# A change to a kernel

A Trainium2 kernel in Tile. Each change is traced through the code before it is run; then its result is given, and at the end why.

## The inputs

The reference program's inputs, by name, type and shape:

~~~text
x: float32 [32, 128, 512]
cond_1024: float32 [32, 512]
L0_cond_ln_g: float32 [512]
L0_cond_ln_b: float32 [512]
L0_cond_Wg: float32 [512, 512]
L0_cond_bg: float32 [512]
L0_cond_Wb: float32 [512, 512]
L0_cond_bb: float32 [512]
L0_cond_Wqkv: float32 [1536, 512]
L0_cond_bqkv: float32 [1536]
L0_cond_Wp: float32 [512, 512]
L0_cond_bp: float32 [512]
L0_cond_W1: float32 [2048, 512]
L0_cond_b1: float32 [2048]
L0_cond_W2: float32 [512, 2048]
L0_cond_b2: float32 [512]
L1_cond_norm1_w: float32 [512]
L1_cond_film1_w: float32 [512, 1024]
L1_cond_film1_b: float32 [1024]
L1_cond_q_w: float32 [512, 512]
L1_cond_q_b: float32 [512]
L1_cond_k_w: float32 [512, 512]
L1_cond_k_b: float32 [512]
L1_cond_v_w: float32 [512, 512]
L1_cond_v_b: float32 [512]
L1_cond_proj_w: float32 [512, 512]
L1_cond_proj_b: float32 [512]
L1_cond_norm2_w: float32 [512]
L1_cond_film2_w: float32 [512, 1024]
L1_cond_film2_b: float32 [1024]
L1_cond_mlp_w1: float32 [512, 2048]
L1_cond_mlp_b1: float32 [2048]
L1_cond_mlp_w2: float32 [2048, 512]
L1_cond_mlp_b2: float32 [512]
~~~

## The kernel

This version passes the check below.

~~~python
from contextlib import ExitStack
import concourse.bass as bass
import concourse.tile as tile
from concourse import mybir
from concourse.bass import ts
from concourse.masks import make_identity
from concourse._compat import with_exitstack
FP = mybir.dt.float32
FR = mybir.dt.float32r
HP = mybir.dt.float16
BF = mybir.dt.bfloat16
AF = mybir.ActivationFunctionType
ALU = mybir.AluOpType
AX = mybir.AxisListType
B, N, D = 32, 128, 512
P = 128
KC = D // P
HEADS, HD = 16, 32
F = 4 * D
FC = F // P
G = 4
NG = B // G
EPS_LN = 1e-5
EPS_RMS = 1e-6
ISD = float(D) ** -0.5
C_BQ0, C_BK0, C_BV0, C_BK1, C_BV1, C_B1 = range(0, 24, 4)
NCOLS = C_B1 + FC
(R_BG, R_LNG, R_LNB, R_BB, R_SC1, R_SH1, R_N1, R_SC2, R_SH2, R_N2,
 R_BP0, R_BP1, R_B2, R_BQ1) = range(14)
E_SHIFT = 11 * 0.6931471805599453
PARTS = ((0, 0), (0, 1), (1, 0))
@with_exitstack
def cond_seq_kernel(ctx: ExitStack, tc, x, condT, wcond, w0, w1, wk1, wm1, wm2, cols, rows, out):
    nc = tc.nc
    ctx.enter_context(nc.allow_non_contiguous_dma(reason="broadcast rows"))
    const = ctx.enter_context(tc.tile_pool(name="const", bufs=1))
    big = ctx.enter_context(tc.tile_pool(name="big", bufs=20))
    dp = ctx.enter_context(tc.tile_pool(name="dp", bufs=5))
    pp = ctx.enter_context(tc.tile_pool(name="pp", bufs=8))
    lp = ctx.enter_context(tc.tile_pool(name="lp", bufs=7))
    sm = ctx.enter_context(tc.tile_pool(name="sm", bufs=4))
    dram = ctx.enter_context(tc.tile_pool(name="dram", bufs=1, space=bass.MemoryType.DRAM))
    ps_mm = ctx.enter_context(tc.tile_pool(name="ps_mm", bufs=2, space=bass.MemoryType.PSUM))
    ps_s = ctx.enter_context(tc.tile_pool(name="ps_s", bufs=2, space=bass.MemoryType.PSUM))
    ps_e = ctx.enter_context(tc.tile_pool(name="ps_e", bufs=4, space=bass.MemoryType.PSUM))
    def mm_tile(name):
        return ps_mm.tile([P, D], FP, tag="mm", name=name)
    def s_tile(name):
        return ps_s.tile([P, D], FP, tag="s", name=name)
    def e_bank(name):
        return ps_e.tile([P, D], FP, tag="e", name=name)
    def w_tile(name, dt=FR, shape=(P, KC, D)):
        return big.tile(list(shape), dt, tag="w", name=name)
    def d_tile(name, dt=FR, shape=(P, 2, D)):
        return dp.tile(list(shape), dt, tag="d", name=name)
    def p_tile(name, dt=FP, shape=(P, D)):
        return pp.tile(list(shape), dt, tag="p", name=name)
    def l_tile(name):
        return lp.tile([P, D], FP, tag="l", name=name)
    def r_tile(name):
        return const.tile([P, D], FP, tag="row", bufs=3, name=name)
    def chunks(t, n=KC):
        return t.rearrange("p (c f) -> p c f", c=n)
    def load(t, src):
        nc.sync.dma_start(out=t, in_=src)
        return t
    def row_of(r, n=P, make=p_tile):
        t = make(f"row{r}")
        load(t[:n], rows[r].partition_broadcast(n))
        return t
    ident = const.tile([P, P], FP, name="ident")
    make_identity(nc, ident)
    neghalf = const.tile([P, 1], FP, name="neghalf")
    nc.gpsimd.memset(neghalf, -0.5)
    col = load(const.tile([P, NCOLS], FP, name="col"), cols)
    cT = load(const.tile([P, KC, B], FP, name="cT"), condT)
    def colb(name, o):
        t = p_tile(name, shape=(P, KC, P))
        nc.vector.tensor_copy(t, col[:, o : o + KC, None].to_broadcast([P, KC, P]))
        return t
    def split_sb(pair, sl, src, eng=None):
        hi, lo = (t[sl] for t in pair)
        nc.vector.tensor_copy(hi, src)
        (eng or nc.gpsimd).tensor_tensor(lo, src, hi.bitcast(FP), ALU.subtract)
    def split_ps(pair, sl, ps):
        hi, lo = (t[sl] for t in pair)
        nc.scalar.copy(hi, ps)
        nc.vector.tensor_tensor(lo, ps, hi.bitcast(FP), ALU.subtract)
    def w_pair(name):
        return w_tile(f"{name}h"), w_tile(f"{name}l")
    def d_pair(name):
        t = d_tile(name)
        return t[:, 0], t[:, 1]
    def load_split(name, src):
        pair = w_pair(name)
        for k in range(KC):
            st = load(p_tile(f"{name}s{k}"), src[:, k])
            split_sb(pair, (slice(None), k), st, nc.vector if k % 2 else nc.gpsimd)
        return pair
    def split_w(name, raw):
        pair = w_pair(name)
        for k in range(KC):
            hi, lo = (t[:, k] for t in pair)
            nc.scalar.copy(hi, raw[:, k])
            nc.gpsimd.tensor_tensor(lo, raw[:, k], hi.bitcast(FP), ALU.subtract)
        return pair
    def sub(pair, *sl):
        return tuple(t[(slice(None), *sl)] for t in pair)
    def mm3(make, terms, done=None):
        calls = [(a[pa], b[pb]) for a, b in terms for pa, pb in PARTS]
        n = len(calls)
        st = {}
        def call(j):
            if j == 0:
                st["ps"] = make()
            nc.tensor.matmul(st["ps"], *calls[j], start=(j == 0), stop=(j == n - 1))
            if j == n - 1 and done:
                done(st["ps"])
        return [lambda j=j: call(j) for j in range(n)]
    def blocks(stream, n):
        def block(j):
            for call in stream[j : j + n]:
                call()
        return [lambda j=j: block(j) for j in range(0, len(stream), n)]
    def run(*streams):
        order = sorted(
            ((j + 0.5) / len(s), i, j) for i, s in enumerate(streams) for j in range(len(s))
        )
        for _, i, j in order:
            streams[i][j]()
    mod = [dram.tile([B, D], FP, name=f"mod{j}") for j in range(6)]
    def cond_product(j, wc):
        ps = mm_tile(f"psc{j}")
        for k in range(KC):
            nc.tensor.matmul(ps[:B], cT[:, k, :], wc[:, k], start=(k == 0), stop=(k == KC - 1))
        return ps[:B]
    def cond_l0(wg, wb, bg, lng, lnb, bb):
        a = p_tile("ca")[:B]
        ps = cond_product(0, wg)
        nc.vector.tensor_tensor(bg, ps, bg, ALU.add)
        nc.vector.tensor_tensor(a, bg, lng, ALU.mult)
        nc.sync.dma_start(out=mod[0], in_=a)
        nc.vector.tensor_tensor(lnb, bg, lnb, ALU.mult)
        nc.vector.tensor_tensor(lnb, lnb, bb, ALU.add)
        ps = cond_product(1, wb)
        nc.vector.tensor_tensor(lnb, ps, lnb, ALU.add)
        nc.sync.dma_start(out=mod[1], in_=lnb)
        pairs = [tuple(t[:B] for t in d_pair(f"cs{j}")) for j in range(2)]
        for pair, t in zip(pairs, (a, lnb)):
            split_sb(pair, (slice(None),), t, nc.vector)
        return pairs
    def cond_w(j):
        return load(w_tile(f"wc{j}", FP), wcond[:, j])
    def cond_scale(i, r_sc, r_n, wc):
        a = p_tile(f"ca{i}")[:B]
        ps = cond_product(2 + 2 * i, wc)
        nc.vector.scalar_tensor_tensor(a, ps, 1.0, row_of(r_sc, B)[:B], ALU.add, ALU.add)
        nc.vector.tensor_tensor(a, a, row_of(r_n, B)[:B], ALU.mult)
        nc.sync.dma_start(out=mod[2 + 2 * i], in_=a)
    def cond_shift(i, r_sh, wc):
        b = p_tile(f"cb{i}")[:B]
        ps = cond_product(3 + 2 * i, wc)
        nc.vector.tensor_tensor(b, ps, row_of(r_sh, B)[:B], ALU.add)
        nc.sync.dma_start(out=mod[3 + 2 * i], in_=b)
    def mod_tile(j, b):
        return load(l_tile(f"mod{j}_{b}"), mod[j][b].partition_broadcast(P))
    xs = [[x[ts(b, P), :] for b in range(B)]]
    for n in range(2):
        xs.append([dram.tile([P, D], FP, name=f"xs{n}_{b}") for b in range(B)])
    mods = {}
    def mod_group(layer, b):
        g, i = divmod(b, G)
        if i == 0:
            mods[layer, g] = [
                load(
                    w_tile(f"mods{layer}_{g}_{j}", FP, (P, G, D)),
                    mod[2 * layer + j][g * G : (g + 1) * G]
                    .rearrange("b d -> (b d)")
                    .partition_broadcast(P),
                )
                for j in range(2)
            ]
        return [t[:, i] for t in mods[layer, g]]
    def load_x(layer, b, tag="x"):
        return load(l_tile(f"{tag}{layer}_{b}"), xs[layer][b])
    def stats_of(name, t, kind):
        st = sm.tile([P, 6], FP, tag="st", name=f"st{name}")
        nc.vector.bn_stats(st, t)
        mv = sm.tile([P, 2], FP, tag="mv", name=f"mv{name}")
        nc.vector.bn_aggr(mv, st)
        v = sm.tile([P, 1], FP, tag="v", name=f"v{name}")
        if kind == "ln":
            nc.vector.tensor_scalar(v, mv[:, 1:2], EPS_LN, None, ALU.add)
        else:
            nc.vector.scalar_tensor_tensor(
                v, mv[:, 0:1], mv[:, 0:1], mv[:, 1:2], ALU.mult, ALU.add
            )
            nc.vector.tensor_scalar(v, v, EPS_RMS, None, ALU.add)
        r = sm.tile([P, 1], FP, tag="r", name=f"r{name}")
        nc.gpsimd.tensor_tensor(r, v, neghalf, ALU.pow)
        return mv[:, 0:1], r
    hs = {}
    def spread(rows_of, b, sel):
        ps = e_bank(f"spread{b}")
        for j, t in enumerate(rows_of):
            nc.tensor.matmul(ps, sel[:, b], t, start=(j == 0), stop=(j == 1))
        return ps
    def prep(layer, b, X=None, modulation=None):
        g, i = divmod(b, G)
        name = f"n{layer}_{b}"
        if i == 0:
            hs[layer, g] = (
                w_pair(name),
                w_tile(f"{name}f", FP) if layer == 1 else None,
                sm.tile([P, G], FP, tag="us", name=f"us{name}") if layer == 1 else None,
            )
        pair, full, us = hs[layer, g]
        X = load_x(layer, b) if X is None else X
        m, r = stats_of(name, X, "rms" if layer else "ln")
        sc, sh = modulation or (
            mod_group(layer, b)
            if layer == 1
            else (mod_tile(2 * layer, b), mod_tile(2 * layer + 1, b))
        )
        h = p_tile(f"h{name}")
        if layer == 0:
            nc.vector.scalar_tensor_tensor(h, X, m, sc, ALU.subtract, ALU.mult)
            nc.vector.scalar_tensor_tensor(h, h, r, sh, ALU.mult, ALU.add)
        else:
            nc.vector.scalar_tensor_tensor(h, X, r, sc, ALU.mult, ALU.mult)
            (nc.gpsimd if layer == 1 else nc.vector).tensor_tensor(h, h, sh, ALU.add)
        if layer == 1:
            nc.vector.scalar_tensor_tensor(
                X, h, 1.0, wu, ALU.mult, ALU.mult, accum_out=us[:, i : i + 1]
            )
        def rest():
            ps = s_tile(f"pst{name}")
            for c in range(KC):
                nc.tensor.transpose(ps[:, ts(c, P)], h[:, ts(c, P)], ident)
            sl = (slice(None), slice(None), ts(i, P))
            if layer == 1:
                hi, lo = (t[sl] for t in pair)
                nc.scalar.copy(full[sl], chunks(ps))
                nc.scalar.copy(hi, chunks(ps))
                nc.gpsimd.tensor_tensor(lo, full[sl], hi.bitcast(FP), ALU.subtract)
            else:
                split_ps(pair, sl, chunks(ps))
        return rest
    row0 = r_tile("row0")
    wu = r_tile("wu")
    row1 = r_tile("row1")
    W0 = {}
    qk, vs, es, os_ = {}, {}, {}, {}
    def l0_row():
        bvb = colb("bvb0", C_BV0)
        pair = d_pair("bvb0s")
        split_sb(pair, (slice(None),), bvb.rearrange("p c f -> p (c f)"))
        bp = row_of(R_BP0)
        def done(ps):
            nc.vector.scalar_tensor_tensor(row0, ps, ISD, bp, ALU.mult, ALU.add)
        run(mm3(
            lambda: mm_tile("psrow0"),
            [(sub(pair, ts(k, P)), sub(W0["p"], k)) for k in range(KC)],
            done,
        ))
    def values0(b):
        g, i = divmod(b, G)
        hT = hs[0, g][0]
        def done(ps):
            if b % 2 == 0:
                vs[b] = w_tile(f"v{b}", BF, (P, 2, HEADS, 3, HD))
            v = vs[b // 2 * 2][:, b % 2]
            psv = ps.rearrange("p (h d) -> p h d", h=HEADS)
            nc.scalar.copy(v[:, :, 0], psv)
            r = p_tile(f"vr{b}")
            rv = r.rearrange("p (h d) -> p h d", h=HEADS)
            nc.vector.tensor_tensor(rv, psv, v[:, :, 0], ALU.subtract)
            nc.scalar.copy(v[:, :, 1], rv)
            nc.gpsimd.tensor_tensor(v[:, :, 2], rv, v[:, :, 1], ALU.subtract)
        return mm3(
            lambda: mm_tile(f"psv{b}"),
            [(sub(hT, k, ts(i, P)), sub(W0["v"], k)) for k in range(KC)],
            done,
        )
    def qk0(s):
        g, c = divmod(s, KC)
        hT = hs[0, g][0]
        qk[s] = d_tile(f"qk{s}", FP)
        calls = []
        for a, (nm, bias) in enumerate((("q", C_BQ0), ("k", C_BK0))):
            def done(ps, a=a, bias=bias):
                nc.scalar.activation(
                    qk[s][:, a], ps, AF.Identity, bias=col[:, bias + c : bias + c + 1], scale=1.0
                )
            calls += mm3(
                lambda nm=nm: mm_tile(f"ps{nm}{s}"),
                [(sub(W0[nm], k, ts(c, P)), sub(hT, k)) for k in range(KC)],
                done,
            )
        return calls
    def energies(s):
        banks = [e_bank(f"pse{s}_{r}") for r in range(4)]
        es[s] = banks
        q, k = qk[s][:, 0], qk[s][:, 1]
        def call(i, r):
            nc.tensor.matmul(
                banks[r][:, ts(i, P)],
                q[32 * r : 32 * r + 32, ts(i, P)],
                k[32 * r : 32 * r + 32, ts(i, P)],
                start=True, stop=True,
            )
        return [lambda i=i, r=r: call(i, r) for i in range(G) for r in range(4)]
    def softmax0(s):
        banks = es[s]
        total = sm.tile([P, 4, G], FP, tag="total", name=f"total{s}")
        eT = w_tile(f"eT{s}", HP, (P, 4, 2 * G, P))
        for r in range(4):
            nm = sm.tile([P, G], FP, tag="nm", name=f"nm{s}_{r}", bufs=8)
            nc.vector.tensor_reduce(nm, chunks(banks[r]), AX.X, ALU.max, negate=True)
            nc.vector.tensor_scalar(nm, nm, E_SHIFT, None, ALU.add)
            e = p_tile(f"e{s}_{r}")
            for i in range(G):
                nc.scalar.activation(
                    e[:, ts(i, P)], banks[r][:, ts(i, P)], AF.Exp,
                    bias=nm[:, i : i + 1], scale=1.0, accum_out=total[:, r, i : i + 1],
                )
            e2 = p_tile(f"e2{s}_{r}", HP, (P, 2, D))
            nc.vector.tensor_copy(e2[:, 0], e)
            nc.gpsimd.tensor_tensor(e2[:, 1], e, e2[:, 0], ALU.subtract)
            nc.sync.dma_start_transpose(out=eT[:, r], in_=e2.rearrange("p a f -> p (a f)"))
        inv = sm.tile([P, 4, G], FP, tag="inv", name=f"inv{s}")
        nc.vector.reciprocal(inv, total)
        nc.vector.tensor_scalar(inv, inv, ISD, None, ALU.mult)
        es[s] = eT, inv
    def heads_out(s):
        g, c = divmod(s, KC)
        eT, inv = es.pop(s)
        if c == 0:
            os_[g] = w_tile(f"o{g}", FP)
        o = os_[g]
        st = {}
        def call(i, r, j):
            if r == 0 and j == 0:
                st[i] = s_tile(f"pso{s}_{i}")
            ps = st[i]
            b = g * G + i
            v = vs[b // 2 * 2][:, b % 2, 4 * c + r].rearrange("p a d -> p (a d)")
            nc.tensor.matmul(
                ps[:, ts(r, 3 * HD)], eT[:, r, j * G + i], v, start=(j == 0), stop=(j == 1)
            )
            if r < 3 or j == 0:
                return
            t = sm.tile([P, 4, HD], FP, tag="ot", name=f"ot{s}_{i}", bufs=2)
            nc.vector.tensor_reduce(
                t, ps[:, : 4 * 3 * HD].rearrange("p (r a d) -> p r d a", r=4, a=3), AX.X, ALU.add
            )
            nc.gpsimd.tensor_tensor(
                o[:, i, ts(c, P)].rearrange("p (r d) -> p r d", r=4), t,
                inv[:, :, i : i + 1].to_broadcast([P, 4, HD]), ALU.mult,
            )
        return [
            lambda i=i, r=r, j=j: call(i, r, j)
            for i in range(G) for r in range(4) for j in range(2)
        ]
    def l0_turn(b):
        g, i = divmod(b, G)
        o = os_[g]
        ps = s_tile(f"psot{b}")
        for c in range(KC):
            nc.tensor.transpose(ps[:, ts(c, P)], o[:, i, ts(c, P)], ident)
        oT = d_pair(f"oT{b}")
        split_ps(oT, (slice(None),), ps)
        return oT
    def l0_end(b, oT):
        X = load_x(0, b, "xe")
        sc, sh = mod_tile(0, b), mod_tile(1, b)
        nc.gpsimd.tensor_tensor(X, X, row0, ALU.add)
        def done(ps):
            nc.vector.tensor_tensor(X, ps, X, ALU.add)
            m, r = stats_of(f"e{b}", X, "ln")
            t = p_tile(f"te{b}")
            nc.vector.scalar_tensor_tensor(t, X, m, sc, ALU.subtract, ALU.mult)
            nc.gpsimd.tensor_tensor(X, X, sh, ALU.add)
            nc.vector.scalar_tensor_tensor(X, t, r, X, ALU.mult, ALU.add)
            nc.sync.dma_start(out=xs[1][b], in_=X)
        return mm3(
            lambda: mm_tile(f"psp{b}"),
            [(sub(oT, ts(k, P)), sub(W0["p"], k)) for k in range(KC)],
            done,
        )
    cq = const.tile([P, KC], FP, name="cq")
    W1 = {}
    def l1_wu(wq):
        bb = colb("bwu", C_BK1)
        ps = mm_tile("pswu")
        for k in range(KC):
            nc.tensor.matmul(ps, bb[:, k], wq[:, k], start=(k == 0), stop=(k == KC - 1))
        nc.vector.tensor_copy(wu, ps)
    w1d = {
        nm: [dram.tile([P, KC, D], FP, name=f"w1d{nm}{q}") for q in "hl"] for nm in ("m", "vp")
    }
    def l1_product(nm, a, bb, c):
        ps = e_bank(f"ps{nm}{c}")
        for k in range(KC):
            nc.tensor.matmul(ps, a[:, k], bb[:, k], start=(k == 0), stop=(k == KC - 1))
        pair = d_pair(f"w1{nm}{c}")
        split_ps(pair, (slice(None),), ps)
        for t, q in zip(pair, w1d[nm]):
            nc.sync.dma_start(out=q[:, c], in_=t.bitcast(FP))
    def l1_load(nm):
        W1[nm] = w_pair(f"w1{nm}")
        for t, q in zip(W1[nm], w1d[nm]):
            load(t.bitcast(FP), q)
    def l1_cq():
        bq = row_of(R_BQ1)
        for c in range(KC):
            w = load(p_tile(f"wk{c}"), wk1[:, c])
            nc.vector.scalar_tensor_tensor(
                w, w, 1.0, bq, ALU.mult, ALU.mult, accum_out=cq[:, c : c + 1]
            )
    def l1_row(wp):
        bb = colb("brow1", C_BV1)
        ps = mm_tile("psrow1")
        for k in range(KC):
            nc.tensor.matmul(ps, bb[:, k], wp[:, k], start=(k == 0), stop=(k == KC - 1))
        nc.vector.tensor_tensor(row1, ps, row_of(R_BP1), ALU.add)
    Ts, V1, S1 = {}, {}, {}
    def keys1(g):
        hT = hs[1, g][0]
        Ts[g] = w_tile(f"T{g}", FP)
        calls = []
        for c in range(KC):
            def done(ps, c=c):
                nc.scalar.activation(
                    Ts[g][:, c], ps, AF.Identity, bias=cq[:, c : c + 1], scale=1.0
                )
            calls.append(mm3(
                lambda c=c: e_bank(f"psT{g}_{c}"),
                [(sub(W1["m"], k, ts(c, P)), sub(hT, k)) for k in range(KC)],
                done,
            ))
        return calls
    def values1(g):
        hT = hs[1, g][0]
        calls = []
        for i in range(G):
            def done(ps, i=i):
                if i % 2 == 0:
                    V1[g, "t"] = w_tile(f"V{g}_{i}", FR, (P, 2, 2, D))
                t = V1[g, "t"]
                V1[g, i] = t[:, i % 2, 0], t[:, i % 2, 1]
                split_ps(V1[g, i], (slice(None),), ps)
            calls.append(mm3(
                lambda i=i: mm_tile(f"psV{g}_{i}"),
                [(sub(hT, k, ts(i, P)), sub(W1["vp"], k)) for k in range(KC)],
                done,
            ))
        return calls
    def scores1(g):
        full = hs[1, g][1]
        ps = e_bank(f"pss{g}")
        S1[g] = ps
        def call(i, c):
            nc.tensor.matmul(
                ps[:, ts(i, P)], Ts[g][:, c, ts(i, P)], full[:, c, ts(i, P)],
                start=(c == 0), stop=(c == KC - 1),
            )
        return [lambda i=i, c=c: call(i, c) for i in range(G) for c in range(KC)]
    def softmax1(g):
        ps, us = S1[g], hs[1, g][2]
        nm = sm.tile([P, G], FP, tag="nm", name=f"nm1_{g}", bufs=8)
        nc.vector.tensor_reduce(nm, chunks(ps), AX.X, ALU.max)
        nc.vector.tensor_tensor(nm, nm, us, ALU.add)
        nc.vector.tensor_tensor(nm, us, nm, ALU.subtract)
        nc.vector.tensor_scalar(nm, nm, ISD, None, ALU.mult)
        total = sm.tile([P, G], FP, tag="total", name=f"total1_{g}")
        e = p_tile(f"e1_{g}")
        for i in range(G):
            nc.scalar.activation(
                e[:, ts(i, P)], ps[:, ts(i, P)], AF.Exp,
                bias=nm[:, i : i + 1], scale=ISD, accum_out=total[:, i : i + 1],
            )
        inv = sm.tile([P, G], FP, tag="inv", name=f"inv1_{g}")
        nc.vector.reciprocal(inv, total)
        nc.vector.tensor_tensor(
            chunks(e), chunks(e), inv[:, :, None].to_broadcast([P, G, P]), ALU.mult
        )
        S1[g] = e
    def turn1(g):
        e = S1[g]
        pst = s_tile(f"psaT{g}")
        for i in range(G):
            nc.tensor.transpose(pst[:, ts(i, P)], e[:, ts(i, P)], ident)
        aT = d_pair(f"aT{g}")
        split_ps(aT, (slice(None),), pst)
        S1[g] = aT
    def out1(g, i):
        b = g * G + i
        X = load_x(1, b, "xe")
        nc.gpsimd.tensor_tensor(X, X, row1, ALU.add)
        def done(ps):
            nc.vector.tensor_tensor(X, ps, X, ALU.add)
            nc.sync.dma_start(out=xs[2][b], in_=X)
        return mm3(
            lambda: e_bank(f"pso1_{b}"), [(sub(S1[g], ts(i, P)), V1[g, i])], done
        )
    def layer2(g, wa, wb, row2, between):
        hT = hs[2, g][0]
        def hidden(f):
            ps = mm_tile(f"psh{g}_{f}")
            run(mm3(
                lambda: ps,
                [(sub(wa[f // 4], k, ts(f % 4, P)), sub(hT, k)) for k in range(KC)],
            ))
            u = p_tile(f"u{g}_{f}")
            nc.scalar.activation(u, ps, AF.Gelu, bias=col[:, C_B1 + f : C_B1 + f + 1], scale=1.0)
            pair = d_pair(f"u{g}_{f}s")
            split_sb(pair, (slice(None),), u, nc.vector)
            return pair
        us = [hidden(0), hidden(1)]
        accs = [e_bank(f"acc{g}_{i}") for i in range(G)]
        for f in range(FC):
            if f + 2 < FC:
                us.append(hidden(f + 2))
            between(f)
            for i in range(G):
                for j, (pa, pb) in enumerate(PARTS):
                    nc.tensor.matmul(
                        accs[i], us[f][pa][:, ts(i, P)], wb[f // 4][pb][:, f % 4, :],
                        start=(f == 0 and j == 0), stop=(f == FC - 1 and j == len(PARTS) - 1),
                    )
        for i in range(G):
            b = g * G + i
            X = load_x(2, b, "xe")
            nc.gpsimd.tensor_tensor(X, X, row2, ALU.add)
            nc.vector.tensor_tensor(X, accs[i], X, ALU.add)
            nc.sync.dma_start(out=out[ts(b, P), :], in_=X)
    STEPS = KC * NG
    wc = []
    for j in range(2):
        wc.append(w_tile(f"wc{j}", FP))
        for k in range(KC):
            load(wc[j][:, k], wcond[:, j, k])
        if j == 0:
            brows = [row_of(r, B)[:B] for r in (R_BG, R_LNG, R_LNB, R_BB)]
    X0 = [load_x(0, i) for i in range(G)]
    l1a, l1b = (load(w_tile(f"w1r{j}", FP), w1[:, j]) for j in range(2))
    sel = p_tile("sel", FR, (P, G, P))[:B]
    nc.vector.tensor_copy(sel, ident[:B, :G, None].to_broadcast([B, G, P]))
    sc0, sh0 = cond_l0(*wc, *brows)
    raw = {"q": load(w_tile("w0rq", FP), w0[:, 0])}
    rests = [
        prep(0, i, X0[i], (spread(sc0, i, sel), spread(sh0, i, sel))) for i in range(G)
    ]
    raw["k"] = load(w_tile("w0rk", FP), w0[:, 1])
    W0["q"] = split_w("w0q", raw["q"])
    W0["k"] = split_w("w0k", raw["k"])
    for rest in rests:
        rest()
    run(qk0(0))
    for c in range(KC):
        l1_product("m", l1a[:, :, ts(c, P)], l1b, c)
    W0["v"] = split_w("w0v", load(w_tile("w0rv", FP), w0[:, 2]))
    prep(0, G)()
    rest = prep(0, G + 1)
    W0["p"] = split_w("w0p", load(w_tile("w0rp", FP), w0[:, 3]))
    L1 = {}
    def l1_stage(j):
        L1[j] = load(w_tile(f"w1r{j}", FP), w1[:, j])
        return L1[j]
    def l1_chunk(j, c):
        return load(p_tile(f"w1c{j}_{c}", FP, (P, KC, P)), w1[:, j, :, ts(c, P)])
    extras = {
        0: (lambda: None, lambda _: l1_wu(l1a)),
        1: (lambda: None, lambda _: l0_row()),
        3: (lambda: None, lambda _: l1_cq()),
        5: (lambda: cond_w(2), lambda w: cond_scale(0, R_SC1, R_N1, w)),
        7: (lambda: cond_w(3), lambda w: cond_shift(0, R_SH1, w)),
        9: (lambda: cond_w(4), lambda w: cond_scale(1, R_SC2, R_N2, w)),
        11: (lambda: cond_w(5), lambda w: cond_shift(1, R_SH2, w)),
        17: (lambda: l1_stage(3), lambda w: l1_row(w)),
        30: (lambda: l1_load("m"), lambda _: None),
    }
    for c in range(KC):
        extras[18 + c] = (
            lambda c=c: l1_chunk(2, c), lambda a, c=c: l1_product("vp", a, L1[3], c)
        )
    for s in range(STEPS):
        g, c = divmod(s, KC)
        b = s + G + 2
        nrest = prep(0, b) if b < B else prep(1, b - B)
        n = qk0(s + 1) if s + 1 < STEPS else []
        staged = extras[s][0]() if s in extras else None
        ends = [(g - 1) * G + 2 * (c - 2) + j for j in range(2)] if c >= 2 and g else []
        oT = [l0_turn(bb) for bb in ends[:1]]
        run(energies(s))
        run(n[:12])
        softmax0(s)
        oT += [l0_turn(bb) for bb in ends[1:]]
        run(blocks(n[12:], 3), blocks(heads_out(s - 2), 8) if s > 1 else [])
        rest()
        rest = nrest
        for j in range(2):
            if c < 2:
                run(values0(g * G + 2 * c + j))
            elif g:
                run(l0_end(ends[j], oT[j]))
        if s in extras:
            extras[s][1](staged)
    def prep_next(b):
        nonlocal rest
        rest()
        rest = prep(1, b) if b < B else prep(2, b - B) if b < B + G else (lambda: None)
    l1_load("vp")
    K, V = keys1(0), values1(0)
    run(K[0], heads_out(STEPS - 2))
    run(K[1])
    prep_next(6)
    run(K[2])
    run(K[3], heads_out(STEPS - 1))
    prep_next(7)
    oT = [None] * G
    for i in range(G):
        bb = (NG - 1) * G + i
        oT[i] = l0_turn(bb)
        run(V[i])
        if i:
            run(l0_end(bb - 1, oT[i - 1]))
        if i == 2:
            prep_next(8)
    run(l0_end(B - 1, oT[G - 1]))
    wa, wb = {}, {}
    def ff(q):
        wa[q] = load_split(f"w2a{q}", wm1[:, q])
    def fb(q):
        wb[q] = load_split(f"w2b{q}", wm2[:, q])
    for g in range(NG):
        n = g + 1
        K = keys1(n) if n < NG else [[]] * 4
        V = values1(n) if n < NG else [[]] * 4
        run(scores1(g), K[0])
        softmax1(g)
        b = (g + 2) * G
        run(K[1])
        prep_next(b + 1)
        run(K[2])
        prep_next(b + 2)
        run(K[3])
        turn1(g)
        for i in range(G):
            run(V[i])
            if i in (0, 2):
                prep_next(b + 3 + i // 2)
            run(out1(g, i))
        if g == 5:
            ff(0)
            fb(0)
        if g == 6:
            ff(1)
            fb(1)
    row2 = load(r_tile("row2"), rows[R_B2].partition_broadcast(P))
    rest2 = {}
    for g in range(NG):
        def between(f, g=g):
            if g == 0 and f < 8 and f % 2 == 0:
                (ff, fb)[f // 2 % 2](2 + f // 4)
            if g + 1 == NG:
                return
            b = (g + 1) * G
            i, q = divmod(f, 3)
            if i < G and q == 0:
                rest2[i] = prep(2, b + i)
            if i < G and q == 2:
                rest2[i]()
        layer2(g, wa, wb, row2, between)
def kernel(**inputs):
    import numpy as np
    import concourse.bacc as bacc
    from concourse.bass_utils import run_bass_kernel_spmd
    a = {k: np.asarray(v) for k, v in inputs.items()}
    def by_parts(*ws):
        w = np.concatenate(ws, axis=1)
        k, m = w.shape
        return w.reshape(k // P, P, m // D, D).transpose(1, 2, 0, 3)
    def chunked(v):
        return v.reshape(-1, P).T
    wqkv = a["L0_cond_Wqkv"].reshape(D, 3, D)
    bqkv = a["L0_cond_bqkv"].reshape(D, 3)
    f1b, f2b = a["L1_cond_film1_b"], a["L1_cond_film2_b"]
    cols = np.concatenate(
        [
            chunked(v)
            for v in (
                bqkv[:, 0], bqkv[:, 1], bqkv[:, 2],
                a["L1_cond_k_b"], a["L1_cond_v_b"], a["L1_cond_mlp_b1"],
            )
        ],
        axis=1,
    )
    rows = np.stack(
        [
            a["L0_cond_bg"], a["L0_cond_ln_g"], a["L0_cond_ln_b"], a["L0_cond_bb"],
            f1b[:D], f1b[D:], a["L1_cond_norm1_w"], f2b[:D], f2b[D:], a["L1_cond_norm2_w"],
            a["L0_cond_bp"], a["L1_cond_proj_b"], a["L1_cond_mlp_b2"], a["L1_cond_q_b"],
        ]
    )
    feeds = {
        "x": a["x"].reshape(B * N, D),
        "condT": a["cond_1024"].reshape(B, KC, P).transpose(2, 1, 0),
        "wcond": by_parts(
            a["L0_cond_Wg"].T, a["L0_cond_Wb"].T, a["L1_cond_film1_w"], a["L1_cond_film2_w"]
        ),
        "w0": by_parts(wqkv[:, 0].T, wqkv[:, 1].T, wqkv[:, 2].T, a["L0_cond_Wp"].T),
        "w1": by_parts(
            a["L1_cond_q_w"].T, a["L1_cond_k_w"].T, a["L1_cond_v_w"].T, a["L1_cond_proj_w"]
        ),
        "wk1": a["L1_cond_k_w"].reshape(KC, P, D).transpose(1, 0, 2),
        "wm1": by_parts(a["L1_cond_mlp_w1"]),
        "wm2": a["L1_cond_mlp_w2"].reshape(4, KC, P, D).transpose(2, 0, 1, 3),
        "cols": cols,
        "rows": rows,
    }
    nc = bacc.Bacc("TRN2", target_bir_lowering=False, num_devices=1, dynamic_dma_scratch_size=4096)
    arrays, args = {}, []
    for name, v in feeds.items():
        v = np.ascontiguousarray(v)
        arrays[f"in_{name}"] = v
        args.append(
            nc.dram_tensor(
                f"in_{name}", v.shape, mybir.dt.from_np(v.dtype), kind="ExternalInput"
            ).ap()
        )
    args.append(nc.dram_tensor("out_dram", (B * N, D), FP, kind="ExternalOutput").ap())
    with tile.TileContext(nc, schedule_with_timeline_sim=True) as tc:
        cond_seq_kernel(tc, *args)
    r = run_bass_kernel_spmd(nc, [arrays], core_ids=[0])
    return r.results[0]["out_dram"].reshape(B, N, D)
~~~

## The check

Each version is built for the chip and then run in the instruction-level simulator with its race detector on. The run must end, and the outputs must be finite and agree with the reference within bounds. A version can fail by a data race, a semaphore race, a deadlock, NaN or inf, wrong values, a read of memory that it has not written, or a refusal by the build. The simulator fills memory that was never written with NaN and refuses most reads of bytes that still belong to an earlier tile. Tile gives a tile its slot at its first write; tiles of one tag take their slots in the order in which the code first writes them, while other ready work may be reordered; a deadlock over slots is found when the kernel is built.

## Change 1, to the kernel above

~~~diff
--- before.py
+++ after.py
@@ -7,8 +7,6 @@
 from concourse._compat import with_exitstack
 FP = mybir.dt.float32
 FR = mybir.dt.float32r
-HP = mybir.dt.float16
-BF = mybir.dt.bfloat16
 AF = mybir.ActivationFunctionType
 ALU = mybir.AluOpType
 AX = mybir.AxisListType
@@ -27,7 +25,6 @@
 NCOLS = C_B1 + FC
 (R_BG, R_LNG, R_LNB, R_BB, R_SC1, R_SH1, R_N1, R_SC2, R_SH2, R_N2,
  R_BP0, R_BP1, R_B2, R_BQ1) = range(14)
-E_SHIFT = 11 * 0.6931471805599453
 PARTS = ((0, 0), (0, 1), (1, 0))
 @with_exitstack
 def cond_seq_kernel(ctx: ExitStack, tc, x, condT, wcond, w0, w1, wk1, wm1, wm2, cols, rows, out):
@@ -35,9 +32,9 @@
     ctx.enter_context(nc.allow_non_contiguous_dma(reason="broadcast rows"))
     const = ctx.enter_context(tc.tile_pool(name="const", bufs=1))
     big = ctx.enter_context(tc.tile_pool(name="big", bufs=20))
-    dp = ctx.enter_context(tc.tile_pool(name="dp", bufs=5))
-    pp = ctx.enter_context(tc.tile_pool(name="pp", bufs=8))
-    lp = ctx.enter_context(tc.tile_pool(name="lp", bufs=7))
+    dp = ctx.enter_context(tc.tile_pool(name="dp", bufs=4))
+    pp = ctx.enter_context(tc.tile_pool(name="pp", bufs=10))
+    lp = ctx.enter_context(tc.tile_pool(name="lp", bufs=6))
     sm = ctx.enter_context(tc.tile_pool(name="sm", bufs=4))
     dram = ctx.enter_context(tc.tile_pool(name="dram", bufs=1, space=bass.MemoryType.DRAM))
     ps_mm = ctx.enter_context(tc.tile_pool(name="ps_mm", bufs=2, space=bass.MemoryType.PSUM))
@@ -70,10 +67,25 @@
         return t
     ident = const.tile([P, P], FP, name="ident")
     make_identity(nc, ident)
+    nc.scalar.preload_act_table_set("natural_log_exp_and_others")
     neghalf = const.tile([P, 1], FP, name="neghalf")
     nc.gpsimd.memset(neghalf, -0.5)
     col = load(const.tile([P, NCOLS], FP, name="col"), cols)
     cT = load(const.tile([P, KC, B], FP, name="cT"), condT)
+    pick = const.tile([P, G, P], FR, name="pick")
+    for r in range(4):
+        rows_r = slice(32 * r, 32 * r + 32)
+        nc.vector.tensor_tensor(
+            pick[rows_r],
+            ident[rows_r, 32 * r : 32 * r + G, None].to_broadcast([32, G, P]),
+            ident[rows_r, 32 * r + G : 32 * r + 2 * G, None].to_broadcast([32, G, P]),
+            ALU.add,
+        )
+    rootd = const.tile([P, HD], FP, name="rootd")
+    nc.vector.memset(rootd, float(D) ** 0.5)
+    nmx = [const.tile([P, 4, 32], FP, name=f"nmx{j}") for j in range(2)]
+    for t in nmx:
+        nc.gpsimd.memset(t, 0.0)
     def colb(name, o):
         t = p_tile(name, shape=(P, KC, P))
         nc.vector.tensor_copy(t, col[:, o : o + KC, None].to_broadcast([P, KC, P]))
@@ -250,7 +262,7 @@
     wu = r_tile("wu")
     row1 = r_tile("row1")
     W0 = {}
-    qk, vs, es, os_ = {}, {}, {}, {}
+    qk, vs, es, os_, mT = {}, {}, {}, {}, {}
     def l0_row():
         bvb = colb("bvb0", C_BV0)
         pair = d_pair("bvb0s")
@@ -267,16 +279,9 @@
         g, i = divmod(b, G)
         hT = hs[0, g][0]
         def done(ps):
-            if b % 2 == 0:
-                vs[b] = w_tile(f"v{b}", BF, (P, 2, HEADS, 3, HD))
-            v = vs[b // 2 * 2][:, b % 2]
-            psv = ps.rearrange("p (h d) -> p h d", h=HEADS)
-            nc.scalar.copy(v[:, :, 0], psv)
-            r = p_tile(f"vr{b}")
-            rv = r.rearrange("p (h d) -> p h d", h=HEADS)
-            nc.vector.tensor_tensor(rv, psv, v[:, :, 0], ALU.subtract)
-            nc.scalar.copy(v[:, :, 1], rv)
-            nc.gpsimd.tensor_tensor(v[:, :, 2], rv, v[:, :, 1], ALU.subtract)
+            if i == 0:
+                vs[g] = w_tile(f"v{g}", FP)
+            nc.scalar.copy(vs[g][:, i], ps)
         return mm3(
             lambda: mm_tile(f"psv{b}"),
             [(sub(hT, k, ts(i, P)), sub(W0["v"], k)) for k in range(KC)],
@@ -286,21 +291,20 @@
         g, c = divmod(s, KC)
         hT = hs[0, g][0]
         qk[s] = d_tile(f"qk{s}", FP)
-        calls = []
+        streams = []
         for a, (nm, bias) in enumerate((("q", C_BQ0), ("k", C_BK0))):
             def done(ps, a=a, bias=bias):
                 nc.scalar.activation(
                     qk[s][:, a], ps, AF.Identity, bias=col[:, bias + c : bias + c + 1], scale=1.0
                 )
-            calls += mm3(
+            streams.append(mm3(
                 lambda nm=nm: mm_tile(f"ps{nm}{s}"),
                 [(sub(W0[nm], k, ts(c, P)), sub(hT, k)) for k in range(KC)],
                 done,
-            )
-        return calls
+            ))
+        return streams
     def energies(s):
         banks = [e_bank(f"pse{s}_{r}") for r in range(4)]
-        es[s] = banks
         q, k = qk[s][:, 0], qk[s][:, 1]
         def call(i, r):
             nc.tensor.matmul(
@@ -309,69 +313,66 @@
                 k[32 * r : 32 * r + 32, ts(i, P)],
                 start=True, stop=True,
             )
-        return [lambda i=i, r=r: call(i, r) for i in range(G) for r in range(4)]
-    def softmax0(s):
-        banks = es[s]
-        total = sm.tile([P, 4, G], FP, tag="total", name=f"total{s}")
-        eT = w_tile(f"eT{s}", HP, (P, 4, 2 * G, P))
+        run([lambda i=i, r=r: call(i, r) for i in range(G) for r in range(4)])
+        t = nmx[s % 2]
+        nm = sm.tile([P, 4, G], FP, tag="nm", name=f"nm{s}")
         for r in range(4):
-            nm = sm.tile([P, G], FP, tag="nm", name=f"nm{s}_{r}", bufs=8)
-            nc.vector.tensor_reduce(nm, chunks(banks[r]), AX.X, ALU.max, negate=True)
-            nc.vector.tensor_scalar(nm, nm, E_SHIFT, None, ALU.add)
+            nc.vector.tensor_reduce(nm[:, r], chunks(banks[r]), AX.X, ALU.max, negate=True)
+        nc.vector.tensor_copy(t[:, :, :G].bitcast(FR), nm)
+        nc.vector.tensor_tensor(t[:, :, G : 2 * G], nm, t[:, :, :G], ALU.subtract)
+    def maxima(s):
+        ps = e_bank(f"psm{s}")[:, :P]
+        nc.tensor.transpose(ps, nmx[s % 2].rearrange("p r j -> p (r j)"), ident)
+        mT[s] = sm.tile([P, P], FR, tag="mT", name=f"mT{s}", bufs=2)
+        nc.scalar.copy(mT[s], ps)
+    def exponentials(s):
+        banks = [e_bank(f"pst{s}_{r}") for r in range(4)]
+        q, k = qk[s][:, 0], qk[s][:, 1]
+        for i in range(G):
+            for r in range(4):
+                rr = slice(32 * r, 32 * r + 32)
+                nc.tensor.matmul(
+                    banks[r][:, ts(i, P)], pick[rr, i], mT[s][rr], start=True, stop=False
+                )
+            for r in range(4):
+                rr = slice(32 * r, 32 * r + 32)
+                nc.tensor.matmul(
+                    banks[r][:, ts(i, P)], k[rr, ts(i, P)], q[rr, ts(i, P)],
+                    start=False, stop=True,
+                )
+        es[s] = []
+        for r in range(4):
             e = p_tile(f"e{s}_{r}")
-            for i in range(G):
-                nc.scalar.activation(
-                    e[:, ts(i, P)], banks[r][:, ts(i, P)], AF.Exp,
-                    bias=nm[:, i : i + 1], scale=1.0, accum_out=total[:, r, i : i + 1],
-                )
-            e2 = p_tile(f"e2{s}_{r}", HP, (P, 2, D))
-            nc.vector.tensor_copy(e2[:, 0], e)
-            nc.gpsimd.tensor_tensor(e2[:, 1], e, e2[:, 0], ALU.subtract)
-            nc.sync.dma_start_transpose(out=eT[:, r], in_=e2.rearrange("p a f -> p (a f)"))
-        inv = sm.tile([P, 4, G], FP, tag="inv", name=f"inv{s}")
-        nc.vector.reciprocal(inv, total)
-        nc.vector.tensor_scalar(inv, inv, ISD, None, ALU.mult)
-        es[s] = eT, inv
+            nc.scalar.activation(e, banks[r], AF.Exp)
+            es[s].append(e)
     def heads_out(s):
         g, c = divmod(s, KC)
-        eT, inv = es.pop(s)
+        e, v = es.pop(s), vs[g]
         if c == 0:
-            os_[g] = w_tile(f"o{g}", FP)
-        o = os_[g]
-        st = {}
-        def call(i, r, j):
-            if r == 0 and j == 0:
-                st[i] = s_tile(f"pso{s}_{i}")
-            ps = st[i]
-            b = g * G + i
-            v = vs[b // 2 * 2][:, b % 2, 4 * c + r].rearrange("p a d -> p (a d)")
+            os_[g] = w_pair(f"o{g}")
+        pso, pss = s_tile(f"pso{s}"), s_tile(f"pss{s}")
+        for i in range(G):
+            for r in range(4):
+                rr = slice(32 * r, 32 * r + 32)
+                nc.tensor.matmul(
+                    pso[rr, ts(i, P)], v[:, i, 32 * (4 * c + r) : 32 * (4 * c + r) + 32],
+                    e[r][:, ts(i, P)], start=True, stop=True,
+                )
+        for r in range(4):
             nc.tensor.matmul(
-                ps[:, ts(r, 3 * HD)], eT[:, r, j * G + i], v, start=(j == 0), stop=(j == 1)
-            )
-            if r < 3 or j == 0:
-                return
-            t = sm.tile([P, 4, HD], FP, tag="ot", name=f"ot{s}_{i}", bufs=2)
-            nc.vector.tensor_reduce(
-                t, ps[:, : 4 * 3 * HD].rearrange("p (r a d) -> p r d a", r=4, a=3), AX.X, ALU.add
-            )
-            nc.gpsimd.tensor_tensor(
-                o[:, i, ts(c, P)].rearrange("p (r d) -> p r d", r=4), t,
-                inv[:, :, i : i + 1].to_broadcast([P, 4, HD]), ALU.mult,
-            )
-        return [
-            lambda i=i, r=r, j=j: call(i, r, j)
-            for i in range(G) for r in range(4) for j in range(2)
-        ]
-    def l0_turn(b):
+                pss[32 * r : 32 * r + 32], rootd, e[r], start=True, stop=True
+            )
+        w = p_tile(f"rs{s}")
+        nc.scalar.activation(w, pss, AF.Ln)
+        nc.scalar.activation(w, w, AF.Exp, scale=-1.0)
+        nc.vector.tensor_tensor(pss, pss, w, ALU.mult)
+        nc.vector.tensor_tensor(w, pso, w, ALU.mult)
+        nc.vector.scalar_tensor_tensor(w, pss, 2.0, w, ALU.subtract, ALU.mult, reverse0=True)
+        hi, lo = (t[:, c] for t in os_[g])
+        nc.scalar.copy(hi, w)
+        nc.gpsimd.tensor_tensor(lo, w, hi.bitcast(FP), ALU.subtract)
+    def l0_end(b):
         g, i = divmod(b, G)
-        o = os_[g]
-        ps = s_tile(f"psot{b}")
-        for c in range(KC):
-            nc.tensor.transpose(ps[:, ts(c, P)], o[:, i, ts(c, P)], ident)
-        oT = d_pair(f"oT{b}")
-        split_ps(oT, (slice(None),), ps)
-        return oT
-    def l0_end(b, oT):
         X = load_x(0, b, "xe")
         sc, sh = mod_tile(0, b), mod_tile(1, b)
         nc.gpsimd.tensor_tensor(X, X, row0, ALU.add)
@@ -385,7 +386,7 @@
             nc.sync.dma_start(out=xs[1][b], in_=X)
         return mm3(
             lambda: mm_tile(f"psp{b}"),
-            [(sub(oT, ts(k, P)), sub(W0["p"], k)) for k in range(KC)],
+            [(sub(os_[g], k, ts(i, P)), sub(W0["p"], k)) for k in range(KC)],
             done,
         )
     cq = const.tile([P, KC], FP, name="cq")
@@ -468,7 +469,7 @@
         return [lambda i=i, c=c: call(i, c) for i in range(G) for c in range(KC)]
     def softmax1(g):
         ps, us = S1[g], hs[1, g][2]
-        nm = sm.tile([P, G], FP, tag="nm", name=f"nm1_{g}", bufs=8)
+        nm = sm.tile([P, G], FP, tag="nm", name=f"nm1_{g}")
         nc.vector.tensor_reduce(nm, chunks(ps), AX.X, ALU.max)
         nc.vector.tensor_tensor(nm, nm, us, ALU.add)
         nc.vector.tensor_tensor(nm, us, nm, ALU.subtract)
@@ -557,7 +558,7 @@
     W0["k"] = split_w("w0k", raw["k"])
     for rest in rests:
         rest()
-    run(qk0(0))
+    run(*qk0(0))
     for c in range(KC):
         l1_product("m", l1a[:, :, ts(c, P)], l1b, c)
     W0["v"] = split_w("w0v", load(w_tile("w0rv", FP), w0[:, 2]))
@@ -585,26 +586,30 @@
         extras[18 + c] = (
             lambda c=c: l1_chunk(2, c), lambda a, c=c: l1_product("vp", a, L1[3], c)
         )
+    for i in range(G):
+        run(values0(i))
     for s in range(STEPS):
         g, c = divmod(s, KC)
         b = s + G + 2
         nrest = prep(0, b) if b < B else prep(1, b - B)
-        n = qk0(s + 1) if s + 1 < STEPS else []
+        q, k = qk0(s + 1) if s + 1 < STEPS else ([], [])
         staged = extras[s][0]() if s in extras else None
-        ends = [(g - 1) * G + 2 * (c - 2) + j for j in range(2)] if c >= 2 and g else []
-        oT = [l0_turn(bb) for bb in ends[:1]]
-        run(energies(s))
-        run(n[:12])
-        softmax0(s)
-        oT += [l0_turn(bb) for bb in ends[1:]]
-        run(blocks(n[12:], 3), blocks(heads_out(s - 2), 8) if s > 1 else [])
+        if c < 2:
+            ends = [l0_end((g - 1) * G + 2 * c + j) if g else [] for j in range(2)]
+        else:
+            ends = [
+                values0((g + 1) * G + 2 * (c - 2) + j) if g + 1 < NG else [] for j in range(2)
+            ]
+        energies(s)
+        run(q)
+        maxima(s)
+        run(ends[0])
+        exponentials(s)
+        run(k)
+        heads_out(s)
         rest()
         rest = nrest
-        for j in range(2):
-            if c < 2:
-                run(values0(g * G + 2 * c + j))
-            elif g:
-                run(l0_end(ends[j], oT[j]))
+        run(ends[1])
         if s in extras:
             extras[s][1](staged)
     def prep_next(b):
@@ -613,22 +618,17 @@
         rest = prep(1, b) if b < B else prep(2, b - B) if b < B + G else (lambda: None)
     l1_load("vp")
     K, V = keys1(0), values1(0)
-    run(K[0], heads_out(STEPS - 2))
+    run(K[0])
     run(K[1])
     prep_next(6)
     run(K[2])
-    run(K[3], heads_out(STEPS - 1))
+    run(K[3])
     prep_next(7)
-    oT = [None] * G
     for i in range(G):
-        bb = (NG - 1) * G + i
-        oT[i] = l0_turn(bb)
         run(V[i])
-        if i:
-            run(l0_end(bb - 1, oT[i - 1]))
+        run(l0_end((NG - 1) * G + i))
         if i == 2:
             prep_next(8)
-    run(l0_end(B - 1, oT[G - 1]))
     wa, wb = {}, {}
     def ff(q):
         wa[q] = load_split(f"w2a{q}", wm1[:, q])
~~~

### Trace

1. The diff, hunk by hunk.
 - The fp16/bf16 names and `E_SHIFT` go.
 - Pools: `dp` 5→4, `pp` 8→10, `lp` 7→6.
 - An activation table preload is added. New const tiles: `pick` [P,4,128] FR, `rootd` [P,32], and two `nmx` [P,4,32].
 - `values0` writes one `w` tile per group; `qk0` returns two streams.
 - `energies` also takes the maxima; `maxima` transposes them through an `e` bank into `mT`; `exponentials` rebuilds transposed energies in four `e` banks.
 - `heads_out` writes `pso` and `pss` (tag `s`) and a `w` pair; `l0_turn` goes.
 - `nm` drops from 8 to 4 buffers; tag `ot` goes and tag `mT` (2) comes.
 - The main loop and the tail are re-ordered.

2. `pick`: is every byte written? The four `rows_r` slices cover 128 partitions. Partition 32r+p gets 1 at i where p==i or p==4+i, else 0. Both inputs start in the same quadrant.

3. `nmx[s % 2]`: columns 0..3 of each r hold the rounded negated max, 4..7 the remainder, and 8..31 the zeros of `nc.gpsimd.memset(t, 0.0)`. The transpose puts column 32r+j on partition 32r+j, so `mT[s][rr]` holds hi and lo for head r. `pick[rr, i]` adds j=i and j=4+i, giving -max of query q at every key row. The second matmul `k^T q` has keys on rows and queries on columns, so the result is energy minus max. The meaning is right.

4. PSUM flags in `exponentials`. For i=0, bank 0 gets `start=True, stop=False`, then `start=False`. For i=1 the same bank clears its bits, but group i=0 has ended and only bits are cleared, not data. i=3 is the same. Could different row tiles meet in a bank? Bank r only receives row tile r; `psm` is a full transpose whose reader, the ScalarE copy, must finish before that slot is reused. Closed by `nc.scalar.copy(mT[s], ps)` and the slot release.

5. `heads_out`: `pso[rr, ts(i,P)]` takes stationary v [128,32] and moving e[r] [128,128], output in quadrant r. Each start clears only bank × quadrant r, where nothing is open. `pss` rows 32r.. get sqrt(512)·sum over 512 columns, one bank. `Ln` then `Exp(scale=-1)` gives w≈1/pss. Then pss·w, pso·w, and (2−pss·w)·(pso·w): one Newton step. Each VectorE instruction has one PSUM tensor input and fp32 output. `reverse0=True` reads as 2−pss; its definition is not printed.

6. Who wrote `vs[g]`? `values0(0..3)` run before the loop. At s=2, `values0(4)` and `(5)` need rests 4 and 5; rests through s+4=6 are done. At s=3, 6 and 7 are needed and 7 is done. `qk0(4)` at s=3 needs 4..7, also done. At s=26, 28 and 29 are needed, with 30 done.

7. Slots of `w` (20). At s=4g: W0 8, hs 4, one vs, os_ 4 = 17; with a staged cond tile, as at s=5, or the staged `w1` tile, as at s=20, 18. At s=27: W0 8, hs[0,7] 2, vs 2, os_[6] 2, mods 2, hs[1,0] 3 = 19. At s=28, `v` of W0 is free: 6+2+1+4+2+3 = 18. In the tail: W0 p 2, os_ 2, mods 2, hs 6, m and vp 4, T 1, V 2 = 19. No slot cycle.

8. Other tags. `l` (6): at s=4 the prep's three are released by its own VectorE work, then two `l0_end` calls take six, and `run(ends[0])`, `run(ends[1])` free them before the next prep. `p` (10): two pending h, four e, `rs`, one staged chunk = 8; at the start four h follow brows, sel and ca, which are readable to release. `d` (4): qk 2 plus one pair; layer 2 holds three. `e` (4): energies banks are freed by their reduces before `psm`.

9. Space, because the pools are nearly full. Large pools after, per partition: big 20·8192=163840; dp 4·4096=16384; pp 10·2048=20480; lp 6·2048=12288. Sum 212992.

10. Const after, at 32-byte slots: ident 512, neghalf 32, col 36·4=144→160, cT 512, row 3·2048=6144, cq 32, pick 2048, rootd 128, nmx 1024. Sum 10592.

11. `sm` after: st, mv, v, r, us at 32 B ×4 = 640; nm 64·4=256; total 32·4=128; inv 128; mT 2·512=1024. Sum 2176. Total 212992+10592+2176 = 225760.

12. The limit. The Trainium skill's SBUF page gives 224 KiB active per partition = 229376, less the descriptor scratch. Here the scratch is set by `dynamic_dma_scratch_size=4096`, leaving 225280. The new total is 480 bytes over.

13. Does the same count admit the passing code? Before: 163840+20480+16384+14336=215040; const 7392; sm 640+256+256+256+1024=2432; total 224864, which is 416 under. The count agrees with the pass. The change frees 2048 in the large pools and 256 in `sm`, and adds 3200 in const: net +896. Could unpadded slots save it? Then const is 10532 and sm 1632, total 225156, under by 124. But small tiles are padded to 32 bytes per partition, so the padded sum decides.

14. Weighing. Dataflow, slot order, PSUM groups and the reciprocal all hold. The one fault that follows from the numbers is allocation, met at build time on every schedule. The doubt is the builder's exact accounting, since the margin is only 480 bytes. The forecast is that the build refuses for lack of SBUF space.

Verdict before the run: the build refuses it (chance of passing: 39 in 100).

### Result

The version was refused by the build.

~~~text
ValueError: Not enough space for pool "sm" with 2.125 kb per partition, max_allocated=0 in MemoryType.SB. There was 1.5 kb per partition left
  Pool allocated at kernel.py:38
  line 735, in kernel: cond_seq_kernel(tc, *args)
~~~

## Trying a fix

Steps 9 to 14 found this overflow. The message's 2.125 kb is step 11's 2176 bytes for `sm`; the 1.5 kb left makes the shortage 640 bytes, not 480. `bufs=10` on `pp` helped fill the space, while step 8 counts 8 tiles; dropping one frees 2048.

~~~diff
--- before.py
+++ after.py
@@ -34,5 +34,5 @@
     big = ctx.enter_context(tc.tile_pool(name="big", bufs=20))
     dp = ctx.enter_context(tc.tile_pool(name="dp", bufs=4))
-    pp = ctx.enter_context(tc.tile_pool(name="pp", bufs=10))
+    pp = ctx.enter_context(tc.tile_pool(name="pp", bufs=9))
     lp = ctx.enter_context(tc.tile_pool(name="lp", bufs=6))
     sm = ctx.enter_context(tc.tile_pool(name="sm", bufs=4))
~~~

Nine buffers of `pp` take 18432 bytes, so 1536 + 2048 = 3584 bytes are left for the 2176 of `sm`, a margin of 1408. The new risk is a slot cycle in tag `p`, but two pending `h`, four `e`, `rs` and a staged chunk make 8, and `te` is released by its own work. The `w` count stays within 20. What remains is a fault that the refusal hid, such as the mixed dtypes of one accumulation group. Chance of passing: 85 in 100.

The patched version passed the check.

The pass confirms that shrinking `pp` frees enough for `sm`, and that nine slots hold every `p` tile without a deadlock; the version was not run on a chip. The patch cures the fault, since the footprint really shrinks. It gives up one of the two slots that the change added to `pp`. The run does not show whether eight slots would also do.

## Why change 1 failed

All SBUF pools together must fit the space per partition, and `sm`, the last of them opened, meets whatever the others leave. The rule comes from the message and the code. Before the change the smaller `const` kept the sum within the space. The change grows it by a net 896 bytes, more than was free. The split of the space before `sm` is likely as recounted, up to 160 bytes, but the message does not print it.

On a chip. The build refuses this version, so no program exists and nothing reaches a chip.

The trace in hindsight. The forecast was right, and steps 9 to 13 decided it. The size that the message gives for `sm` settles the padding doubt of step 13: the unpadded sum there was 1632.

Step 12 is false in "480 bytes over", as the try found. The printed tiles and the assumed limit of 225280 would leave 1696 bytes for `sm`. The other 160 lie in something not printed, or in a lower limit.

Step 12's limit was partly a guess, and step 13's "416 under" and "under by 124" inherit it. Step 14's "only 480 bytes" repeats the false figure. The patched version, with `big` still at 20, also bears out step 7's finding of no slot cycle.

To carry over. When a change adds const tiles and shifts pool `bufs` in a nearly full SBUF, sum every pool in padded bytes per partition, the last one opened included. Keep a margin for bytes that the printed tiles do not show.
